# A change to a kernel

A Trainium2 kernel in Tile for eight cores. Each change is traced through the code before it is run; then its result is given, and at the end why.

## The inputs

From the reference program:

~~~python
kernel_name = 'mk_conv_seq_d1_conv_nchw512_372756'
_drawn_inputs = setup_float32
def setup_float32(seed: int = 0):
    np.random.seed(seed)
    _w = jnp.asarray
    def _rec_inputs():
        import jax
        import jax.numpy as jnp
        _gk = jax.random.key(0)
        x = 7.22e-05 + 1 * jax.random.normal(jax.random.fold_in(_gk, 1), (16, 512, 32, 32), jnp.float32)
        return x
    x = _rec_inputs()
    def _L0_conv_setup():
        import jax, jax.numpy as jnp
        import numpy as np
        NUM_GROUPS = 32
        EPS = 1e-06
        NUM_HEADS = 8
        def group_norm32(x, gamma, beta):
            b, c, h, w = x.shape
            xf = x.astype(jnp.float32).reshape(b, NUM_GROUPS, -1)
            mean = xf.mean(axis=-1, keepdims=True)
            var = xf.var(axis=-1, keepdims=True)
            xn = ((xf - mean) * jax.lax.rsqrt(var + EPS)).reshape(b, c, h, w)
            xn = xn * gamma[None, :, None, None] + beta[None, :, None, None]
            return xn.astype(x.dtype)
        key = jax.random.key(0)
        ks = jax.random.split(key, 4)
        b, c, h, w = (16, 512, 32, 32)
        x = jax.random.normal(ks[0], (b, c, h, w), dtype=jnp.float32)
        w_qkv = jax.random.normal(ks[1], (3 * c, c), dtype=jnp.float32) * (1.0 / np.sqrt(c))
        b_qkv = jnp.zeros((3 * c,), dtype=jnp.float32)
        w_proj = jax.random.normal(ks[2], (c, c), dtype=jnp.float32) * (1.0 / np.sqrt(c))
        b_proj = jnp.zeros((c,), dtype=jnp.float32)
        gamma = jnp.ones((c,), dtype=jnp.float32)
        beta = jnp.zeros((c,), dtype=jnp.float32)
        return {'x': x, 'w_qkv': w_qkv, 'b_qkv': b_qkv, 'w_proj': w_proj, 'b_proj': b_proj, 'gamma': gamma, 'beta': beta}
    _L0_conv_all = _L0_conv_setup()
    _L0_conv_in = {k: v for k, v in _L0_conv_all.items() if k in ('w_qkv', 'b_qkv', 'w_proj', 'b_proj', 'gamma', 'beta', )}
    del _L0_conv_all
    return {
        "x": x,
        "L0_conv_w_qkv": _L0_conv_in["w_qkv"],
        "L0_conv_b_qkv": _L0_conv_in["b_qkv"],
        "L0_conv_w_proj": _L0_conv_in["w_proj"],
        "L0_conv_b_proj": _L0_conv_in["b_proj"],
        "L0_conv_gamma": _L0_conv_in["gamma"],
        "L0_conv_beta": _L0_conv_in["beta"],
    }
def setup_float32(seed=0):
    import zlib
    import numpy as np
    out = dict(_drawn_inputs(seed))
    spreads = {'L0_conv_b_qkv': (0.0, 0.1),
     'L0_conv_b_proj': (0.0, 0.1),
     'L0_conv_gamma': (1.0, 0.2),
     'L0_conv_beta': (0.0, 0.1)}
    factors = {}
    for name, (base, spread) in spreads.items():
        noise = np.random.default_rng([zlib.crc32(name.encode()), seed]).standard_normal(out[name].shape)
        drawn = base * np.exp(spread * noise) if base else spread * noise
        out[name] = jnp.asarray(drawn.astype(out[name].dtype))
    for name, factor in factors.items():
        out[name] = (out[name] * factor).astype(out[name].dtype)
    return out
def setup_inputs():
    return {k: jnp.asarray(v).astype(jnp.bfloat16) for k, v in setup_float32(0).items()}
~~~

## The kernel

This version passes the check below.

~~~python
import concourse.bass as bass
import concourse.tile as tile
from concourse import mybir
from concourse.masks import make_identity
from concourse.libnrt import PhysicalAddress
from concourse.kernels.custom_comms.operand import get_peer_info
BF = mybir.dt.bfloat16
F32 = mybir.dt.float32
ACT = mybir.ActivationFunctionType
OP = mybir.AluOpType
ET = mybir.EngineType
L2P = {PhysicalAddress.from_phys(p).to_logical(): PhysicalAddress.from_phys(p) for p in range(128)}
NB = 2
NT = 4
HW = 1024
SCALE = 0.125
CYC = 3
RZ_LO = 1e-30
RZ_HI = 1e30
EPS = 1e-6
LAG1 = (14, 14, 14, 14, 14, 14, 13, 13, 12, 11, 10, 9, 8, 6, 4, 2)
SLICES = {0: [(0, 512), (512, 512)], 1: [(0, 512), (512, 256), (768, 256)]}
def input_shard_spec():
    return {"x": (("core_a", "core_b", "hbm"), None, None, None)}
class Step:
    __slots__ = ("b", "si", "n0", "ns", "pair", "ms", "unit")
class Unit:
    __slots__ = ("b", "si", "n0", "ns", "pair", "steps", "idx", "ptiles")
def build_units():
    units = []
    for b in range(NB):
        combos = []
        for si, (n0, ns) in enumerate(SLICES[b]):
            for pair in range(4):
                combos.append((si, n0, ns, pair))
        for si, n0, ns, pair in combos:
            u = Unit()
            u.b, u.si, u.n0, u.ns, u.pair, u.idx = b, si, n0, ns, pair, len(units)
            u.steps = []
            u.ptiles = {}
            units.append(u)
    steps = []
    for u in units:
        per = 512 // u.ns
        for m0 in range(0, 8, per):
            s = Step()
            s.b, s.si, s.n0, s.ns, s.pair, s.unit = u.b, u.si, u.n0, u.ns, u.pair, u
            s.ms = list(range(m0, m0 + per))
            u.steps.append(len(steps))
            steps.append(s)
    return units, steps
def kernel(tc, ins, outs):
    nc = tc.nc
    out = outs[0]
    x, wqkv, bqkv = ins["x"], ins["L0_conv_w_qkv"], ins["L0_conv_b_qkv"]
    wproj, bproj = ins["L0_conv_w_proj"], ins["L0_conv_b_proj"]
    gamma, beta = ins["L0_conv_gamma"], ins["L0_conv_beta"]
    units, steps = build_units()
    pieces = [(b, si, n0, ns) for b in range(NB) for si, (n0, ns) in enumerate(SLICES[b])]
    LAST = pieces[-1][:2]
    parts = [(p[0], p[1], p[3], c0, c1) for p in pieces for c0, c1 in ([(0, 2), (2, 4)] if p[0] == 1 else [(0, 4)])]
    SBLAND = [(1, 1), (1, 2)]
    NEAR = [(1, 2, 3), (4, 5, 6, 7)]
    land = {}
    for b, si, ns, c0, c1 in parts:
        for g in range(2):
            if (b, si) in SBLAND:
                continue
            land[b, si, c0, g] = nc.dram_tensor(f"land_{b}_{si}_{c0}_{g}", [len(NEAR[g]), (c1 - c0) * 128, ns], BF)
    redo = [nc.dram_tensor(f"redo_{b}", [8, 512, HW], BF) for b in range(NB)]
    from contextlib import ExitStack
    with ExitStack() as st:
        def pool(name, bufs=1, **kw):
            return st.enter_context(tc.tile_pool(name=name, bufs=bufs, **kw))
        const = pool("const")
        psS = pool("psS", 3, space=bass.MemoryType.PSUM)
        psM = pool("psM", 2, space=bass.MemoryType.PSUM)
        ppool = pool("ppool", 26)
        work = pool("work", 2)
        opool = pool("opool", 2)
        xs = [const.tile([128, NT, HW], BF, name=f"x{b}") for b in range(NB)]
        xn = [const.tile([128, NT, HW], BF, name=f"xn{b}") for b in range(NB)]
        wT = const.tile([128, NT, 1536], BF, name="wT")
        wpT = const.tile([128, NT, 512], BF, name="wpT")
        qk = [[const.tile([128, 2, HW], BF, name=f"qk{b}_{p}") for p in range(4)] for b in range(NB)]
        vv = [[const.tile([128, 8, 65], BF, name=f"v{b}_{m}") for m in range(8)] for b in range(NB)]
        ident = const.tile([128, 128], BF, name="ident")
        gmat = const.tile([128, 128], F32, name="gmat")
        par = const.tile([24, 128], BF, name="par")
        parT = const.tile([128, 24], F32, name="parT")
        bvb = const.tile([128, 512], BF, name="bvb")
        rzall = const.tile([128, 128], F32, name="rzall")
        def xsrc(b, t):
            return x[b, t * 128:(t + 1) * 128].rearrange("p h w -> p (h w)")
        for t in range(NT):
            nc.sync.dma_start(out=xs[0][:, t], in_=xsrc(0, t))
        nc.gpsimd.dma_start(out=par[0:4], in_=gamma.rearrange("(t p) -> t p", p=128))
        nc.gpsimd.dma_start(out=par[4:8], in_=beta.rearrange("(t p) -> t p", p=128))
        nc.gpsimd.dma_start(out=par[8:12], in_=bproj.rearrange("(t p) -> t p", p=128))
        nc.gpsimd.dma_start(out=par[12:24], in_=bqkv.rearrange("(t p) -> t p", p=128))
        for k in range(NT):
            nc.sync.dma_start(out=wT[:, k, 0:1024], in_=wqkv[0:1024, k * 128:(k + 1) * 128], transpose=True)
        for k in range(NT):
            nc.sync.dma_start(out=wT[:, k, 1024:1536], in_=wqkv[1024:1536, k * 128:(k + 1) * 128], transpose=True)
        for k in range(NT):
            nc.sync.dma_start(out=wpT[:, k, :], in_=wproj[:, k * 128:(k + 1) * 128], transpose=True)
        nc.sync.dma_start(out=bvb[:], in_=bqkv[1024:1536].rearrange("(a n) -> a n", a=1).to_broadcast([128, 512]))
        nc.sync.dma_start(out=xs[1][:], in_=x[1].rearrange("(t p) h w -> p t (h w)", p=128))
        st.enter_context(tc.manual_schedule(engines={ET.PE, ET.DVE, ET.Activation, ET.Pool}))
        make_identity(nc, ident[:])
        nc.gpsimd.memset(gmat[:], 1.0 / 16)
        nc.gpsimd.affine_select(out=gmat[:].rearrange("p (g j) -> p g j", j=16), in_=gmat[:].rearrange("p (g j) -> p g j", j=16),
                                pattern=[[-16, 8], [0, 16]], compare_op=OP.is_ge, fill=0.0, base=0, channel_multiplier=1)
        nc.gpsimd.affine_select(out=gmat[:].rearrange("p (g j) -> p g j", j=16), in_=gmat[:].rearrange("p (g j) -> p g j", j=16),
                                pattern=[[16, 8], [0, 16]], compare_op=OP.is_ge, fill=0.0, base=15, channel_multiplier=-1)
        for b in range(NB):
            for m in range(8):
                nc.gpsimd.memset(vv[b][m][:, :, 64:65], 1.0)
        def mm_tile(shape, dtype, name):
            return psM.tile(shape, dtype, name=name, tag="mm")
        wm = const.tile([128, 512], BF, name="wm")
        nc.vector.memset(wm[:], 0.0)
        epst = const.tile([128, 1], F32, name="epst")
        nc.vector.memset(epst[:], EPS)
        sq = const.tile([128, 1], F32, name="sq")
        nc.scalar.activation(sq[:], epst[:], ACT.Sqrt)
        def warm(n):
            wps = psS.tile([128, 2, 512], F32, name="wps", tag="s")
            for i in range(n):
                nc.tensor.matmul(wps[:, 0], wm[:, 0:128], wm[:], start=True, stop=True)
        warm(18)
        gT, bT, bpT, bqT = parT[:, 0:4], parT[:, 4:8], parT[:, 8:12], parT[:, 12:24]
        st2s = [const.tile([128, NT + 1, 2], F32, name=f"st2_{b}") for b in range(NB)]
        abt = [const.tile([128, 2, NT], F32, name=f"ab{b}") for b in range(NB)]
        def stat_tiles(b, halves):
            bss = {}
            for t, hs in halves:
                bss[t] = work.tile([128, 2, 6], F32, name=f"bs{t}")
                for h in hs:
                    nc.vector.bn_stats(bss[t][:, h], xs[b][:, t, h * 512:(h + 1) * 512])
            for t, hs in halves:
                nc.vector.bn_aggr(st2s[b][:, t], bss[t][:, 0:len(hs)].rearrange("p a f -> p (a f)"))
            for t, hs in halves:
                mt = st2s[b][:, t, 0:1]
                nc.vector.scalar_tensor_tensor(st2s[b][:, t, 1:2], mt, mt, st2s[b][:, t, 1:2], op0=OP.mult, op1=OP.add)
                if len(hs) == 1:
                    nc.vector.tensor_scalar(st2s[b][:, t], st2s[b][:, t], 0.5, None, op0=OP.mult)
        def stat_act(b, t, col, lo):
            junk = const.tile([128, HW], BF, name=f"junk{lo}", tag="junk")
            src = xs[b][:, t, lo:HW]
            nc.scalar.activation(junk[:, lo:HW], src, ACT.Identity, scale=1.0 / HW, accum_out=st2s[b][:, col, 0:1])
            nc.scalar.activation(junk[:, lo:HW], src, ACT.Square, scale=1.0 / 32, accum_out=st2s[b][:, col, 1:2])
        def stat_fin(b):
            st2 = st2s[b]
            gp = mm_tile([128, NT, 2], F32, "gp")
            nc.tensor.matmul(gp[:].rearrange("p t k -> p (t k)"), gmat[:], st2[:, 0:NT].rearrange("p t k -> p (t k)"), start=True, stop=(b == 1))
            if b == 0:
                nc.tensor.matmul(gp[:, NT - 1], gmat[:], st2[:, NT], start=False, stop=True)
            var = work.tile([128, NT], F32, name="var")
            gs = work.tile([128, NT, 2], F32, name="gs")
            nc.vector.tensor_copy(gs[:], gp[:])
            nc.vector.tensor_tensor(var[:], gs[:, :, 0], gs[:, :, 0], op=OP.mult)
            nc.vector.tensor_tensor(var[:], gs[:, :, 1], var[:], op=OP.subtract)
            rstd = work.tile([128, NT], F32, name="rstd")
            if b == 0:
                nc.vector.tensor_scalar(var[:], var[:], 0.0, None, op0=OP.max)
                nc.scalar.activation(rstd[:], var[:], ACT.Sqrt, bias=epst[:])
                ptp = mm_tile([128, 24], BF, "ptp")
                nc.tensor.transpose(ptp[:], par[:], ident[0:24, 0:24])
                nc.vector.tensor_copy(parT[:], ptp[:])
                warm(10)
                nc.vector.reciprocal(rstd[:], rstd[:])
            else:
                nc.vector.tensor_scalar(var[:], var[:], 0.0, EPS, op0=OP.max, op1=OP.add)
                ri = rstd[:].bitcast(mybir.dt.int32)
                nc.vector.tensor_scalar(ri, var[:].bitcast(mybir.dt.int32), 1, None, op0=OP.logical_shift_right)
                nc.vector.tensor_scalar(ri, ri, -1, 0x5F3759DF, op0=OP.mult, op1=OP.add)
                tmp = work.tile([128, NT], F32, name="tmp")
                for _ in range(3):
                    nc.gpsimd.tensor_tensor(tmp[:], rstd[:], rstd[:], op=OP.mult)
                    nc.gpsimd.tensor_tensor(tmp[:], tmp[:], var[:], op=OP.mult)
                    nc.gpsimd.tensor_scalar(tmp[:], tmp[:], -0.5, 1.5, op0=OP.mult, op1=OP.add)
                    nc.gpsimd.tensor_tensor(rstd[:], rstd[:], tmp[:], op=OP.mult)
            a, bb = abt[b][:, 0], abt[b][:, 1]
            eng = nc.vector if b == 0 else nc.gpsimd
            eng.tensor_tensor(a, rstd[:], gT, op=OP.mult)
            eng.tensor_tensor(bb, gs[:, :, 0], a, op=OP.mult)
            eng.tensor_tensor(bb, bT, bb, op=OP.subtract)
        def xnorm(b, t, h=None):
            a, bb = abt[b][:, 0], abt[b][:, 1]
            hs = slice(0, HW) if h is None else slice(h * 512, h * 512 + 512)
            if b == 0 and t == 1:
                nc.scalar.activation(xn[b][:, t, hs], xs[b][:, t, hs], ACT.Identity, bias=bb[:, t:t + 1], scale=a[:, t:t + 1])
            elif b == 0:
                nc.vector.tensor_scalar(xn[b][:, t, hs], xs[b][:, t, hs], a[:, t:t + 1], bb[:, t:t + 1], op0=OP.mult, op1=OP.add)
            else:
                nc.gpsimd.tensor_scalar(xn[b][:, t], xs[b][:, t], a[:, t:t + 1], bb[:, t:t + 1], op0=OP.mult, op1=OP.add)
        stat_act(0, 1, 1, 0)
        stat_act(0, 3, 4, 512)
        stat_tiles(0, [(0, (0, 1)), (2, (0, 1)), (3, (0,))])
        stat_fin(0)
        for h in range(2):
            for t in (0, 2, 3, 1):
                xnorm(0, t, h)
        KORD = (0, 2, 3, 1)
        def f_qk(b, pair, which, half):
            def go():
                ps = mm_tile([128, 512], F32, "qkps")
                ot = which * 4 + pair
                for k in KORD:
                    nc.tensor.matmul(ps[:], wT[:, k, ot * 128:(ot + 1) * 128], xn[b][:, k, half * 512:(half + 1) * 512],
                                     start=(k == KORD[0]), stop=(k == KORD[-1]))
                nc.vector.tensor_scalar(qk[b][pair][:, which, half * 512:(half + 1) * 512], ps[:], bqT[:, ot:ot + 1], None, op0=OP.add)
            return go
        def f_v(b, m):
            def go():
                ps = mm_tile([128, 512], F32, "vps")
                for k in range(NT):
                    nc.tensor.matmul(ps[:], xn[b][:, k, m * 128:(m + 1) * 128], wT[:, k, 1024:1536],
                                     start=(k == 0), stop=(k == NT - 1))
                nc.vector.tensor_tensor(vv[b][m][:, :, 0:64], ps[:].rearrange("p (h d) -> p h d", d=64),
                                        bvb[:].rearrange("p (h d) -> p h d", d=64), op=OP.add)
            return go
        o_tiles = {}
        oT_tiles = {}
        avs = {}
        zoff = [0]
        def f_av(u, es):
            nt = u.ns // 128
            ne = len(es)
            def go():
                av = mm_tile([128, 512], F32, "av")
                for q, e in enumerate(es):
                    for j in range(nt):
                        c = (q * nt + j) * 65
                        for m in range(8):
                            pt, off = u.ptiles[m]
                            nc.tensor.matmul(av[:, c:c + 65], pt[:, e, off + j * 128: off + (j + 1) * 128],
                                             vv[u.b][m][:, u.pair * 2 + e, :], start=(m == 0), stop=(m == 7))
                z0 = zoff[0]
                zoff[0] += ne * nt
                if es[0] == 0:
                    o_tiles[u.idx] = opool.tile([128, nt, 128], BF, name="o", tag="o")
                rz = rzall[:, z0:z0 + ne * nt].rearrange("p (e n a) -> p e n a", e=ne, a=1)
                avv = av[:, 0:ne * nt * 65].rearrange("p (e n d) -> p e n d", e=ne, d=65)
                nc.vector.reciprocal(rz, avv[:, :, :, 64:65])
                ov = o_tiles[u.idx][:, :, es[0] * 64:(es[-1] + 1) * 64].rearrange("p n (e d) -> p e n d", e=ne)
                nc.vector.tensor_tensor(ov, avv[:, :, :, 0:64], rz.to_broadcast([128, ne, nt, 64]), op=OP.mult)
            return go
        def f_tr(u):
            nt = u.ns // 128
            def go():
                key = (u.b, u.si)
                if key not in oT_tiles:
                    oT_tiles[key] = opool.tile([128, 4, u.ns], BF, name=f"oT{u.ns}", tag="oT")
                tp = mm_tile([128, u.ns], BF, "trps")
                for j in range(nt):
                    nc.tensor.transpose(tp[:, j * 128:(j + 1) * 128], o_tiles[u.idx][:, j], ident[:])
                nc.vector.tensor_copy(oT_tiles[key][:, u.pair], tp[:])
            return go
        y_tiles = {}
        def f_proj(b, si, n0, ns, ct):
            def go():
                key = (b, si)
                if ct == 0:
                    y_tiles[key] = opool.tile([128, NT, ns], BF, name=f"y{ns}", tag="y")
                ps = mm_tile([128, ns], F32, "pjps")
                for k in range(NT):
                    nc.tensor.matmul(ps[:], wpT[:, k, ct * 128:(ct + 1) * 128], oT_tiles[key][:, k], start=(k == 0), stop=(k == NT - 1))
                nc.vector.scalar_tensor_tensor(y_tiles[key][:, ct], ps[:], bpT[:, ct:ct + 1], xs[b][:, ct, n0:n0 + ns], op0=OP.add, op1=OP.add)
                if ct == NT - 1:
                    send(b, si, n0, ns, 2 * b, NT)
                elif b == 1 and ct == 1:
                    send(b, si, n0, ns, 0, 2)
            return go
        part_no = {(b, si, c0): i for i, (b, si, _, c0, _) in enumerate(parts)}
        for b, si, ns, c0, c1 in parts:
            for g in range(2):
                if (b, si) in SBLAND:
                    land[b, si, c0, g] = const.tile([128, len(NEAR[g]), c1 - c0, ns], BF, name=f"land_{b}_{si}_{c0}_{g}")
        flags = const.tile([1, 8, 16], F32, name="flags")
        cc = st.enter_context(tc.collective(replica_groups=[list(range(8))], shared_outs=[l[:] for l in land.values()] + [r[:] for r in redo] + [flags[:]],
                                            sems=2 * len(parts) + 1 + NB))
        first = [True]
        outr = out.rearrange("(q b) c h w -> b q c (h w)", b=NB)
        outv = out.rearrange("(q b) (t p) h w -> b p q t (h w)", b=NB, p=128)
        def send(b, si, n0, ns, c0, c1):
            recv = [cc.sems[2 * part_no[b, si, c0] + g] for g in range(2)]
            y = y_tiles[b, si]
            ld = [land[b, si, c0, g] for g in range(2)]
            for arm in tc.SwitchCoreId(engines=[ET.Pool, ET.SP], n=128):
                r = arm.logical % 8
                base = arm.logical - r
                if r != 0:
                    pi = get_peer_info(arm.pa, L2P[base])
                    g = 0 if r in NEAR[0] else 1
                    i = NEAR[g].index(r)
                    cc.remote_dma(ld[g][:, i] if (b, si) in SBLAND else ld[g][i].rearrange("(t p) n -> p t n", p=128), y[:, c0:c1], remote_sem=recv[g], pid=pi.peer_pid,
                                  routing_id=pi.peer_routing_id, dma_engine_mask=pi.peer_dma_mask)
                else:
                    if first[0]:
                        cc.wait_entry_barrier(synchronizes=[])
                    nc.sync.dma_start(out=outv[b][:, 0, c0:c1, n0:n0 + ns], in_=y[:, c0:c1])
                    for g in range(2):
                        tot = sum(bin(get_peer_info(L2P[base + q], arm.pa).peer_dma_mask).count("1") for q in NEAR[g])
                        cc.wait_inc(recv[g], tot, acquire=[ld[g][:]])
                        q0, q1 = NEAR[g][0], NEAR[g][-1] + 1
                        if (b, si) in SBLAND:
                            for ct in range(c0, c1):
                                nc.sync.dma_start(out=outv[b][:, q0:q1, ct, n0:n0 + ns], in_=ld[g][:, :, ct - c0])
                        else:
                            nc.sync.dma_start(out=outr[b][q0:q1, c0 * 128:c1 * 128, n0:n0 + ns], in_=ld[g][:])
            first[0] = False
        pre = []
        def last_pre(cts):
            b, si, n0, ns = pieces[-1]
            if LAST not in y_tiles:
                y_tiles[LAST] = opool.tile([128, NT, ns], BF, name="ylast", tag="y")
            for ct in cts:
                ps2 = mm_tile([128, 2, 256], F32, "pl") if ct == 2 else psS.tile([128, 2, 512], F32, name="pl", tag="s")
                pre.append(ps2[:, 0, 0:ns])
                nc.tensor.matmul(pre[ct], ident[:], xs[b][:, ct, n0:n0 + ns], start=True, stop=False)
                for k in range(3):
                    nc.tensor.matmul(pre[ct], wpT[:, k, ct * 128:(ct + 1) * 128], oT_tiles[LAST][:, k], start=False, stop=False)
        def last_fin():
            b, si, n0, ns = pieces[-1]
            y = y_tiles[LAST]
            for ct in range(NT):
                nc.tensor.matmul(pre[ct], wpT[:, 3, ct * 128:(ct + 1) * 128], oT_tiles[LAST][:, 3], start=False, stop=True)
                if ct % 2:
                    nc.scalar.activation(y[:, ct], pre[ct], ACT.Identity, bias=bpT[:, ct:ct + 1])
                    send(b, si, n0, ns, ct - 1, ct + 1)
                else:
                    nc.vector.tensor_scalar(y[:, ct], pre[ct], bpT[:, ct:ct + 1], None, op0=OP.add)
        MM = 0.263
        fill = []
        avq = []
        other = {}
        nsteps = len(steps)
        first_unit = {}
        for u in units:
            first_unit.setdefault((u.b, u.pair), u.steps[0])
        bstart = {0: 0, 1: min(u.steps[0] for u in units if u.b == 1)}
        vdone = [0, 0]
        def add(rel, dl, cost, fn, vb=None, rank=0):
            fill.append([rel, dl, len(fill), cost, fn, vb, rank])
        B1REL = 30
        half1 = {}
        for u in units:
            if u.n0 >= 512:
                half1.setdefault((u.b, u.pair), u.steps[0])
        for b in range(NB):
            for pair in range(4):
                st0 = first_unit[b, pair]
                for half in range(2):
                    for which in (1, 0):
                        if b == 0 and pair == 0 and half == 0:
                            continue
                        dl = half1[b, pair] - 3 if (half == 1 and which == 0) else st0 + 4 * half - 3
                        add(0 if b == 0 else B1REL, dl, 4 * MM, f_qk(b, pair, which, half))
            for m in range(8):
                add(0 if b == 0 else B1REL, bstart[b] + 10 + m, 4 * MM, f_v(b, m), b)
        lastu = {}
        for u in units:
            lastu[u.b, u.si] = u
            end = u.steps[-1] + 1
            nt = u.ns // 128
            n = len(u.steps)
            for es in ([(0, 1)] if nt <= 2 else [(0,), (1,)]):
                i = 4 * len(avq) + 3
                avq.append((end, i + (LAG1[(i - 67) // 4] if i >= 64 else max(16, min(24, 24 - (i - 16) * 8 // 24))), u, f_av(u, es), es[-1] == 1))
        for t in range(NT):
            other.setdefault(12 + 3 * t, []).append(lambda t=t: stat_tiles(1, [(t, (0, 1))]))
        other.setdefault(24, []).append(lambda: stat_fin(1))
        for t in range(NT):
            other.setdefault(25, []).append(lambda t=t: xnorm(1, t))
        S = {}
        def emit_qk(s):
            stp = steps[s]
            t = psS.tile([128, 2, 512], F32, name="s", tag="s")
            S[s] = t
            for i, m in enumerate(stp.ms):
                for e in range(2):
                    q = qk[stp.b][stp.pair]
                    nc.tensor.matmul(t[:, e, i * stp.ns:(i + 1) * stp.ns], q[64 * e:64 * e + 64, 1, m * 128:(m + 1) * 128],
                                     q[64 * e:64 * e + 64, 0, stp.n0:stp.n0 + stp.ns], start=True, stop=True)
        def emit_exp(s):
            stp = steps[s]
            p = ppool.tile([128, 2, 512], BF, name="p", tag="p")
            nc.scalar.activation(p[:], S[s][:], ACT.Exp, scale=SCALE)
            for i, m in enumerate(stp.ms):
                stp.unit.ptiles[m] = (p, i * stp.ns)
        PAV = 1.06
        PJ0 = (66, 84)
        future = {}
        for u in units:
            e = max(a[1] for a in avq if a[2] is u)
            future["tr", u.idx] = (e + 2, u.ns // 128 * 0.066)
            if lastu[u.b, u.si] is u:
                for ct in range(4):
                    future["pj", u.b, u.si, ct] = (PJ0[u.si] + 2 * ct if u.b == 0 else e + 4 + CYC * (ct // 2), 4 * MM * u.ns / 512)
        def rate(s):
            items = [(a[1], PAV) for a in avq] + [(f[1], f[3]) for f in fill] + list(future.values())
            items.sort()
            best, w = 0.0, 0.0
            for d, c in items:
                w += c
                best = max(best, w / max(1, (min(d, nsteps) - s) // CYC + 1))
            return best
        later = []
        def emit_av(s):
            _, _, u, fn, last = avq.pop(0)
            later.append((2, fn))
            if last:
                d, c = future.pop(("tr", u.idx))
                add(s + 1, s + CYC, c, f_tr(u), rank=4)
                if lastu[u.b, u.si] is u and (u.b, u.si) != LAST:
                    for ct in range(4):
                        d, c = future.pop(("pj", u.b, u.si, ct))
                        add(s + CYC + 1, d if u.b == 0 else s + 2 * CYC + CYC * (ct // 2), c, f_proj(u.b, u.si, u.n0, u.ns, ct), rank=3)
        for which in (1, 0):
            f_qk(0, 0, which, 0)()
        f0 = min((f for f in fill if f[0] <= 0), key=lambda f: (f[1], f[2]))
        fill.remove(f0)
        f0[4]()
        for q in range(CYC):
            emit_qk(q)
        budget = 0.0
        for c0 in range(0, nsteps, CYC):
            cyc = range(c0, min(nsteps, c0 + CYC))
            s = cyc[-1]
            for q in cyc:
                emit_exp(q)
            budget = min(budget, 0.6) + rate(s)
            for q in cyc:
                for fn in other.pop(q, []):
                    fn()
            while True:
                cand = [f for f in fill if f[0] <= s]
                f = min(cand, key=lambda f: (f[1], f[2])) if cand else None
                a = avq[0] if avq and avq[0][0] <= c0 + 1 and vdone[avq[0][2].b] == 8 else None
                if f is not None and (f[1] <= s or (budget >= f[3] * 0.5 and not (a and a[1] <= f[1]))):
                    fill.remove(f)
                    if f[5] is not None:
                        vdone[f[5]] += 1
                    later.append((f[6], f[4]))
                    budget -= f[3]
                elif a is not None and (a[1] <= s or budget >= PAV / 2):
                    emit_av(s)
                    budget -= PAV
                else:
                    break
            for _, fn in sorted(later, key=lambda it: it[0]):
                fn()
            later.clear()
            for q in range(s + 1, min(nsteps, s + 1 + CYC)):
                emit_qk(q)
        assert len(avq) <= 1 and all(f[3] < 0.4 for f in fill), (len(avq), fill)
        for f in sorted(fill, key=lambda f: (f[1], f[2])):
            f[4]()
        fill.clear()
        last_pre((0, 1, 2))
        while avq:
            emit_av(nsteps)
        for _, fn in later:
            fn()
        last_pre((3,))
        for f in fill:
            f[4]()
        last_fin()
        g1 = const.tile([128, 128], F32, name="g1")
        g2 = const.tile([128, 128], F32, name="g2")
        gs = const.tile([128, 1], F32, name="gsum")
        ones = const.tile([128, 1], F32, name="ones")
        mine = const.tile([1, 16], F32, name="mine")
        tot = const.tile([1, 1], F32, name="tot")
        toti = const.tile([1, 1], mybir.dt.int32, name="toti")
        nc.vector.memset(ones[:], 1.0)
        nc.vector.tensor_scalar(g1[:], rzall[:], RZ_LO, None, op0=OP.is_ge)
        nc.vector.scalar_tensor_tensor(g2[:], rzall[:], RZ_HI, g1[:], op0=OP.is_le, op1=OP.mult)
        nc.vector.tensor_reduce(gs[:], g2[:], axis=mybir.AxisListType.X, op=OP.add)
        cnt = mm_tile([1, 1], F32, "cnt")
        nc.tensor.matmul(cnt[:], gs[:], ones[:], start=True, stop=True)
        nc.vector.tensor_copy(mine[:], cnt[:].to_broadcast([1, 16]))
        fsem = cc.sems[2 * len(parts)]
        inc = cc.remote_dma_broadcast_einops(flags[:], mine[:], remote_sem=fsem, repeat="R p f -> S p R f")
        cc.wait_inc(fsem, inc, acquire=[flags[:]])
        nc.vector.tensor_reduce(tot[:], flags[:, :, 0], axis=mybir.AxisListType.X, op=OP.add)
        nc.vector.tensor_copy(toti[:], tot[:])
        good = nc.values_load(toti[0:1, 0:1], min_val=0, max_val=8 * 128 * 128)
        def slow(b):
            y = xn[b]
            with tc.For_i(0, HW, 128) as n0:
                oT = opool.tile([128, 4, 128], BF, name="oTs", tag="oT")
                for pair in range(4):
                    o = opool.tile([128, 1, 128], BF, name="os", tag="o")
                    qs = work.tile([128, 128], BF, name="qs")
                    nc.vector.tensor_copy(qs[:], qk[b][pair][:, 0, bass.ds(n0, 128)])
                    for e in range(2):
                        h = slice(64 * e, 64 * e + 64)
                        sc = psS.tile([128, 2, 512], F32, name="sc", tag="s")
                        for m in range(2):
                            nc.tensor.matmul(sc[:, m], qs[h], qk[b][pair][h, 1, m * 512:(m + 1) * 512], start=True, stop=True)
                        scf = sc[:].rearrange("p a f -> p (a f)")
                        mx = work.tile([128, 1], F32, name="mx")
                        nc.vector.tensor_reduce(mx[:], scf, axis=mybir.AxisListType.X, op=OP.max)
                        nc.vector.tensor_scalar(mx[:], mx[:], -SCALE, None, op0=OP.mult)
                        p = ppool.tile([128, 2, 512], BF, name="ps", tag="p")
                        pf = p[:].rearrange("p a f -> p (a f)")
                        nc.scalar.activation(pf, scf, ACT.Exp, scale=SCALE, bias=mx[:])
                        pt = mm_tile([128, 8, 128], BF, "pts")
                        for m in range(8):
                            nc.tensor.transpose(pt[:, m], pf[:, m * 128:(m + 1) * 128], ident[:])
                        pts = ppool.tile([128, 8, 128], BF, name="ptsb", tag="p")
                        nc.vector.tensor_copy(pts[:], pt[:])
                        av = mm_tile([128, 512], F32, "avs")
                        for m in range(8):
                            nc.tensor.matmul(av[:, 0:65], pts[:, m], vv[b][m][:, pair * 2 + e, :], start=(m == 0), stop=(m == 7))
                        rz = work.tile([128, 1], F32, name="rzs")
                        nc.vector.reciprocal(rz[:], av[:, 64:65])
                        nc.vector.tensor_scalar(o[:, 0, h], av[:, 0:64], rz[:], None, op0=OP.mult)
                    tp = mm_tile([128, 128], BF, "tps")
                    nc.tensor.transpose(tp[:], o[:, 0], ident[:])
                    nc.vector.tensor_copy(oT[:, pair], tp[:])
                for ct in range(NT):
                    ps = mm_tile([128, 128], F32, "pjs")
                    for k in range(NT):
                        nc.tensor.matmul(ps[:], wpT[:, k, ct * 128:(ct + 1) * 128], oT[:, k], start=(k == 0), stop=(k == NT - 1))
                    nc.vector.scalar_tensor_tensor(y[:, ct, bass.ds(n0, 128)], ps[:], bpT[:, ct:ct + 1], xs[b][:, ct, bass.ds(n0, 128)], op0=OP.add, op1=OP.add)
            recv = cc.sems[2 * len(parts) + 1 + b]
            for arm in tc.SwitchCoreId(engines=[ET.Pool, ET.SP], n=128):
                r = arm.logical % 8
                base = arm.logical - r
                if r != 0:
                    pi = get_peer_info(arm.pa, L2P[base])
                    cc.remote_dma(redo[b][r].rearrange("(t p) n -> p t n", p=128), y[:], remote_sem=recv, pid=pi.peer_pid,
                                  routing_id=pi.peer_routing_id, dma_engine_mask=pi.peer_dma_mask)
                else:
                    tot_r = sum(bin(get_peer_info(L2P[base + q], arm.pa).peer_dma_mask).count("1") for q in range(1, 8))
                    nc.sync.dma_start(out=outv[b][:, 0], in_=y[:])
                    cc.wait_inc(recv, tot_r, acquire=[redo[b][:]])
                    nc.sync.dma_start(out=outr[b][1:8], in_=redo[b][1:8])
        with tc.If(good != 8 * 128 * 128, preferred_fallthrough_block=False):
            for b in range(NB):
                slow(b)
~~~

## The check

Each version is built for the chip and then run in the instruction-level simulator with its race detector on. The run must end, and the outputs must be finite and agree with the reference within bounds. A version can fail by a data race, a semaphore race, a deadlock, NaN or inf, wrong values, a read of memory that it has not written, or a refusal by the build. The simulator fills memory that was never written with NaN and refuses most reads of bytes that still belong to an earlier tile. Tile gives a tile its slot at its first write; tiles of one tag take their slots in the order in which the code first writes them, while other ready work may be reordered; a deadlock over slots is found when the kernel is built.

## Change 1, to the kernel above

~~~diff
--- before.py
+++ after.py
@@ -228,15 +228,13 @@
         def f_av(u, es):
             nt = u.ns // 128
             ne = len(es)
-            def go():
-                av = mm_tile([128, 512], F32, "av")
-                for q, e in enumerate(es):
-                    for j in range(nt):
-                        c = (q * nt + j) * 65
-                        for m in range(8):
-                            pt, off = u.ptiles[m]
-                            nc.tensor.matmul(av[:, c:c + 65], pt[:, e, off + j * 128: off + (j + 1) * 128],
-                                             vv[u.b][m][:, u.pair * 2 + e, :], start=(m == 0), stop=(m == 7))
+            groups = [(q, e, j) for q, e in enumerate(es) for j in range(nt)]
+            def mm(av, q, e, j, m, start, stop):
+                c = (q * nt + j) * 65
+                pt, off = u.ptiles[m]
+                nc.tensor.matmul(av[:, c:c + 65], pt[:, e, off + j * 128: off + (j + 1) * 128],
+                                 vv[u.b][m][:, u.pair * 2 + e, :], start=start, stop=stop)
+            def evac(av):
                 z0 = zoff[0]
                 zoff[0] += ne * nt
                 if es[0] == 0:
@@ -246,6 +244,22 @@
                 nc.vector.reciprocal(rz, avv[:, :, :, 64:65])
                 ov = o_tiles[u.idx][:, :, es[0] * 64:(es[-1] + 1) * 64].rearrange("p n (e d) -> p e n d", e=ne)
                 nc.vector.tensor_tensor(ov, avv[:, :, :, 0:64], rz.to_broadcast([128, ne, nt, 64]), op=OP.mult)
+            def go():
+                av = mm_tile([128, 512], F32, "av")
+                for g in groups:
+                    for m in range(8):
+                        mm(av, *g, m, m == 0, m == 7)
+                evac(av)
+            def tail(between):
+                av = mm_tile([128, 512], F32, "av")
+                for m0, m1, fn in ((0, 4, between[0]), (4, 6, between[1]), (6, 8, None)):
+                    for m in range(m0, m1):
+                        for g in groups:
+                            mm(av, *g, m, m == 0 and g == groups[0], m == 7)
+                    if fn:
+                        fn()
+                evac(av)
+            go.tail = tail
             return go
         def f_tr(u):
             nt = u.ns // 128
@@ -311,17 +325,18 @@
                         else:
                             nc.sync.dma_start(out=outr[b][q0:q1, c0 * 128:c1 * 128, n0:n0 + ns], in_=ld[g][:])
             first[0] = False
-        pre = []
+        pre = {}
         def last_pre(cts):
             b, si, n0, ns = pieces[-1]
             if LAST not in y_tiles:
                 y_tiles[LAST] = opool.tile([128, NT, ns], BF, name="ylast", tag="y")
             for ct in cts:
                 ps2 = mm_tile([128, 2, 256], F32, "pl") if ct == 2 else psS.tile([128, 2, 512], F32, name="pl", tag="s")
-                pre.append(ps2[:, 0, 0:ns])
-                nc.tensor.matmul(pre[ct], ident[:], xs[b][:, ct, n0:n0 + ns], start=True, stop=False)
+                pre[ct] = ps2[:, 0, 0:ns]
+                if ct % 2:
+                    nc.tensor.matmul(pre[ct], ident[:], xs[b][:, ct, n0:n0 + ns], start=True, stop=False)
                 for k in range(3):
-                    nc.tensor.matmul(pre[ct], wpT[:, k, ct * 128:(ct + 1) * 128], oT_tiles[LAST][:, k], start=False, stop=False)
+                    nc.tensor.matmul(pre[ct], wpT[:, k, ct * 128:(ct + 1) * 128], oT_tiles[LAST][:, k], start=(k == 0 and ct % 2 == 0), stop=False)
         def last_fin():
             b, si, n0, ns = pieces[-1]
             y = y_tiles[LAST]
@@ -331,7 +346,7 @@
                     nc.scalar.activation(y[:, ct], pre[ct], ACT.Identity, bias=bpT[:, ct:ct + 1])
                     send(b, si, n0, ns, ct - 1, ct + 1)
                 else:
-                    nc.vector.tensor_scalar(y[:, ct], pre[ct], bpT[:, ct:ct + 1], None, op0=OP.add)
+                    nc.vector.scalar_tensor_tensor(y[:, ct], pre[ct], bpT[:, ct:ct + 1], xs[b][:, ct, n0:n0 + ns], op0=OP.add, op1=OP.add)
         MM = 0.263
         fill = []
         avq = []
@@ -417,7 +432,7 @@
                 if lastu[u.b, u.si] is u and (u.b, u.si) != LAST:
                     for ct in range(4):
                         d, c = future.pop(("pj", u.b, u.si, ct))
-                        add(s + CYC + 1, d if u.b == 0 else s + 2 * CYC + CYC * (ct // 2), c, f_proj(u.b, u.si, u.n0, u.ns, ct), rank=3)
+                        add(s + CYC + 1 + (CYC if u.b and ct > 1 else 0), d if u.b == 0 else s + 2 * CYC + CYC * (ct // 2), c, f_proj(u.b, u.si, u.n0, u.ns, ct), rank=3)
         for which in (1, 0):
             f_qk(0, 0, which, 0)()
         f0 = min((f for f in fill if f[0] <= 0), key=lambda f: (f[1], f[2]))
@@ -432,18 +447,21 @@
             for q in cyc:
                 emit_exp(q)
             budget = min(budget, 0.6) + rate(s)
+            vready = [v == 8 for v in vdone]
+            tr_done = False
             for q in cyc:
                 for fn in other.pop(q, []):
                     fn()
             while True:
-                cand = [f for f in fill if f[0] <= s]
+                cand = [f for f in fill if f[0] <= s and not (f[6] == 4 and tr_done)]
                 f = min(cand, key=lambda f: (f[1], f[2])) if cand else None
-                a = avq[0] if avq and avq[0][0] <= c0 + 1 and vdone[avq[0][2].b] == 8 else None
+                a = avq[0] if avq and avq[0][0] <= c0 + 1 and vready[avq[0][2].b] else None
                 if f is not None and (f[1] <= s or (budget >= f[3] * 0.5 and not (a and a[1] <= f[1]))):
                     fill.remove(f)
                     if f[5] is not None:
                         vdone[f[5]] += 1
                     later.append((f[6], f[4]))
+                    tr_done = tr_done or f[6] == 4
                     budget -= f[3]
                 elif a is not None and (a[1] <= s or budget >= PAV / 2):
                     emit_av(s)
@@ -455,15 +473,15 @@
             later.clear()
             for q in range(s + 1, min(nsteps, s + 1 + CYC)):
                 emit_qk(q)
-        assert len(avq) <= 1 and all(f[3] < 0.4 for f in fill), (len(avq), fill)
+        assert len(avq) == 1, (len(avq), fill)
         for f in sorted(fill, key=lambda f: (f[1], f[2])):
             f[4]()
         fill.clear()
-        last_pre((0, 1, 2))
-        while avq:
-            emit_av(nsteps)
-        for _, fn in later:
-            fn()
+        last_pre((0, 2))
+        fn = avq[0][3]
+        emit_av(nsteps)
+        later.clear()
+        fn.tail((lambda: last_pre((1,)), None))
         last_pre((3,))
         for f in fill:
             f[4]()
~~~

### Trace

1. Hunks in order.
   - `f_av` is split into `mm`, `evac`, `go` and `tail`. It touches tag "mm" (psM, two slots of one bank), tag "o" (opool, two slots) and `rzall`.
   - `last_pre` keeps `pre` in a dict and drops the identity matmul for even `ct`.
   - `last_fin` adds `xs` on VectorE for even `ct`.
   - In `emit_av`, batch-1 projections with `ct > 1` are released CYC later.
   - The cycle loop gains `vready` and `tr_done`, so at most one rank-4 item (a transpose) is queued per cycle.
   - The ending asserts `len(avq) == 1` and calls `fn.tail`, with `last_pre((1,))` inside it.

2. `tail` and the written-bits. The last unit has ns=256, so nt=2 and there are four groups at columns 0, 65, 130 and 195 of one bank. Only `m == 0 and g == groups[0]` starts. That start clears the whole bank over the four quadrants, so the other three groups overwrite at m=0 and add from m=1. The Trainium skill's PSUM page gives this as one of the two idioms for groups sharing a bank, with disjoint columns, which holds here. By its start and the written bits, the accumulation is sound.

3. `last_pre` and `last_fin`. Even `ct` starts at k=0, odd `ct` starts at the identity matmul, and k=3 stops in `last_fin`. `scalar_tensor_tensor` reads one PSUM tensor, a [128,1] scalar and `xs` in SBUF, which is legal; the residual enters once either way. Slots: ct 0, 1 and 3 take the three "s" slots; ct 2 and `av` take the two "mm" slots; the closing `f_tr` takes av's slot after `evac`. Nothing is stuck here.

4. `assert len(avq) == 1`. There are 128 steps, and the last cycle has c0=126, s=127. The last entry has end 128 > 127, so it stays. Entry 30 has end 124 and deadline 123+4=127, so it is forced at s=127 at the latest. Exactly one remains.

5. Can `tr_done` build a backlog of transposes, and what holds their `o` tiles? Entries 24 to 31 of `avq` are one per unit (units 12 to 19), and each opens a new "o" tile. Ends of entries 24 to 27: 100, 104, 108, 112. Deadlines: 111, 114, 117, 120. Entry 23 (second half of unit 11) has end 96 and deadline 108.

6. The budget. Summed by deadline, the work up to 90 is about 74 over 30 cycles, or 2.47 a cycle, the tightest prefix. So by s=89 the work due by 90 is about done, with a carry c roughly between -0.5 and 0.5. Then, in deadline order:
   - s=92: a qk (1.05) and entry 19.
   - s=95: a transpose, a qk, entry 20.
   - s=98: a qk, entry 21.
   - s=101: a transpose, entry 22, the last qk.

   The rates are about 2.24, 2.37, 2.16 and 2.16, against that spending of 8.96, so c is nearly unchanged.

7. s=104, c0=102. About 19.3 of work remains over 9 cycles, so the rate is 2.14. Entry 23 goes (1.06), leaving 1.08+c. Entry 24 has end 100 ≤ 103 and passes `budget >= PAV / 2`, so it goes too. If the last qk slipped from 101, the capped carry still lets both go. Two units finish in one cycle: o(11) and o(12) fill both "o" slots. Both transposes get rel 105 and dl 107. Projections ct 0 and 1 of piece (1,0) get rel 108, dl 110.

8. s=107. tr(11) is chosen; `not (f[6] == 4 and tr_done)` holds back tr(12). Entry 25 (unit 13, end 104 ≤ 106) goes. `sorted(later, key=lambda it: it[0])` puts av (rank 2) before tr (rank 4). The evacuation into o(13) waits for tr(11) to free o(11). PE reaches tr(11) right after the av matmuls, using the other "mm" slot, so this cycle gets through. It leaves o(12) and o(13) live, with tr(12) not yet written in the code. About 0.84+c is unspent and capped at 0.6.

9. s=110, c0=108. Items due by 110 are tr(12), tr(13) and two projections, about 2.37 over one cycle, so the rate is 2.37 and the budget about 2.97. tr(12) and the projections are forced, leaving about 0.73. tr(13) is held by `tr_done`. Entry 26 (unit 14, end 108 ≤ 109) passes 0.73 ≥ 0.53. The emitted order is av(14), pj0, pj1, tr(12).

10. Can that order run on two "mm" slots and two "o" slots? `manual_schedule` covers PE and DVE, so code order holds on each.
    - PE: av(14) fills "mm" slot A, pj0 fills slot B, and pj1 needs A or B back.
    - DVE: after the reciprocal, the `tensor_tensor` of av(14) is the first write of o(14). Both "o" slots are held by o(12) and o(13), so it waits for tr(12).
    - Slot A is read by that blocked `tensor_tensor`. Slot B is read by pj0's `scalar_tensor_tensor`, behind it on DVE. Neither slot returns.
    - PE stands at pj1, and tr(12) is behind it.

    DVE waits for PE's tr(12), and PE waits for DVE. This is a closed cycle. Without `tr_done`, tr(12) would have been written at s=107.

11. What if the carry is low enough (c below about -0.44) that entry 26 misses s=110? At s=113 tr(13) and the two later projections consume the budget. At s=116 entries 26 and 27 both go. tr(14) is written at 119 and tr(15) at 122. At 122 the piece (1,1) projections (rel 120, dl 122) sort before tr(15), rank 3 before 4. They would read `oT_tiles[key][:, 3]` before its first write. That branch fails as well.

12. `vready` only delays an av until all eight V tiles were queued in an earlier cycle. The `ct > 1` delay moves a send later but keeps the order of sends, and no semaphore count changes. Both close.

13. Weighing. By its start and the written bits, the arithmetic of the tail is sound. The fault is the one-transpose cap against two "o" slots and two "mm" slots. The most likely cycle is s=110, where av(14) waits for a transpose written behind two projections. The budget was followed approximately, so a schedule that slips past is possible, with the unwritten `oT` read as the next risk. The forecast is a slot deadlock, found at build.

Verdict before the run: it deadlocks (chance of passing: 22 in 100).

### Result

The version deadlocked.

~~~text
concourse.bass_interp.DeadlockException: Deadlock detected!
Tile o_2702 (needed by I-2704, InstTensorTensor from kernel.py::246) is waiting for a slot of tag 'o' (without tag= or offset=, a tile's tag is its name) of pool 'opool' (bufs=2); all of that tag's slots are held by o_2582, o_2639.
Tile pjps_2712 (needed by I-2713, InstMatmult from kernel.py::283) is waiting for a slot of tag 'mm' of pool 'psM' (bufs=2); all of that tag's slots are held by av_2669, pjps_2706.
If the tiles on a line above must be live at the same time, raise bufs= for their tag or give some of them another tag.
Core 0, ins I-2711, InstTensorScalarPtr from kernel.py::284 deadlocked waiting for instruction I-2704, InstTensorTensor from kernel.py::246 to start in instruction I-2711
Core 0, ins I-2714, InstMatmult from kernel.py::283 deadlocked waiting for instruction I-2713, InstMatmult from kernel.py::283 to start in instruction I-2714
Core 0, ins I-2715, InstMatmult from kernel.py::283 deadlocked waiting for instruction I-2714, InstMatmult from kernel.py::283 to start in instruction I-2715
Core 0, ins I-2717, InstTensorScalarPtr from kernel.py::284 deadlocked waiting for instruction I-2716, InstMatmult from kernel.py::283 to complete in instruction I-2717
Core 0, ins I-2717, InstTensorScalarPtr from kernel.py::284 deadlocked waiting for instruction I-2711, InstTensorScalarPtr from kernel.py::284 to start in instruction I-2717
Core 0, ins I-2718, BassTileSwitchBlock from kernel.py::305 deadlocked waiting for instruction I-2711, InstTensorScalarPtr from kernel.py::284 to complete in instruction I-2718
Core 0, ins I-2718, BassTileSwitchBlock from kernel.py::305 deadlocked waiting for instruction I-2717, InstTensorScalarPtr from kernel.py::284 to complete in instruction I-2718
Core 0, ins I-2913, InstMatmult from kernel.py::272 deadlocked waiting for instruction I-2713, InstMatmult from kernel.py::283 to start in instruction I-2913
Core 0, ins I-2913, InstMatmult from kernel.py::27
~~~

## Why change 1 failed

Another version passed the same check. Against the failing version:

~~~diff
--- before.py
+++ after.py
@@ -78,6 +78,7 @@
         ppool = pool("ppool", 26)
         work = pool("work", 2)
         opool = pool("opool", 2)
+        oopool = pool("oopool", 3)
         xs = [const.tile([128, NT, HW], BF, name=f"x{b}") for b in range(NB)]
         xn = [const.tile([128, NT, HW], BF, name=f"xn{b}") for b in range(NB)]
         wT = const.tile([128, NT, 1536], BF, name="wT")
@@ -238,7 +239,7 @@
                 z0 = zoff[0]
                 zoff[0] += ne * nt
                 if es[0] == 0:
-                    o_tiles[u.idx] = opool.tile([128, nt, 128], BF, name="o", tag="o")
+                    o_tiles[u.idx] = oopool.tile([128, nt, 128], BF, name="o", tag="o")
                 rz = rzall[:, z0:z0 + ne * nt].rearrange("p (e n a) -> p e n a", e=ne, a=1)
                 avv = av[:, 0:ne * nt * 65].rearrange("p (e n d) -> p e n d", e=ne, d=65)
                 nc.vector.reciprocal(rz, avv[:, :, :, 64:65])
@@ -255,7 +256,7 @@
                 for m0, m1, fn in ((0, 4, between[0]), (4, 6, between[1]), (6, 8, None)):
                     for m in range(m0, m1):
                         for g in groups:
-                            mm(av, *g, m, m == 0 and g == groups[0], m == 7)
+                            mm(av, *g, m, m == 0 and g == groups[0], m == 7 and g == groups[-1])
                     if fn:
                         fn()
                 evac(av)
@@ -511,7 +512,7 @@
             with tc.For_i(0, HW, 128) as n0:
                 oT = opool.tile([128, 4, 128], BF, name="oTs", tag="oT")
                 for pair in range(4):
-                    o = opool.tile([128, 1, 128], BF, name="os", tag="o")
+                    o = oopool.tile([128, 1, 128], BF, name="os", tag="o")
                     qs = work.tile([128, 128], BF, name="qs")
                     nc.vector.tensor_copy(qs[:], qk[b][pair][:, 0, bass.ds(n0, 128)])
                     for e in range(2):
~~~

The rule, from the check and the message: a tile's first write waits for a slot of its tag, and a slot returns only after the old tile's readers are done. `f[6] == 4 and tr_done` lets one transpose per cycle into `later`, while two units can finish in one cycle. The transpose that frees an "o" tile therefore slips behind a later unit's av and two projections.

The message shows the cycle. I-2704, av_2669's normalisation, needs o_2702, but o_2582 and o_2639 hold both "o" slots. I-2711, which would release pjps_2706, stands behind I-2704. Both "mm" slots are thus held, and I-2713, the first matmul of pjps_2712, waits. I-2913, the `nc.tensor.transpose` of `f_tr`, stands behind I-2713; it is likely the reader of o_2582.

The 32 instructions from av_2669 to o_2702, and the too-short gaps before it, fit three successive 256-column units, likely 12, 13 and 14.

The first kernel also has two "o" slots. There nothing capped transposes, so a due one was written in its cycle.

`oopool = pool("oopool", 3)` and the tile taken from it cure this: o_2702 gets a third slot, and the vector queue goes on to I-2711. The cap remains.

On a chip. The build stops while the instructions are being ordered, so no program exists and nothing reaches a chip.

The trace in hindsight. The forecast was right, by the true cause. Step 10 decided it: o(12) and o(13) hold "o", av(14) and pj0 hold "mm", pj1 waits, and tr(12) is behind. The message has the same shape, and the switch block after I-2717 fits ct 1 of batch 1.

One claim in step 6 is false: the prefix up to 90 is not the tightest at the start. At s=2 the twelve items due by 16 cost 12.62 over five cycles, or 2.52 a cycle. The forecast does not rest on it. Its spending of 8.96 is 8.98, which changes nothing. Recounted: 128 steps; 74.06 over 30 cycles gives 2.47; 19.28 over 9 gives 2.14; at s=110, 2.37 + 0.6 leaves 0.73, above 0.53.

The result settles the carry left open in step 6: entry 26 went at s=110, likely. Step 11's second fault belonged to the other branch. The passing version keeps the same selection code, so its order is the same and does not reach that branch.

To carry over. When a change caps or delays the work that frees a tile, count the tiles of that tag alive in the worst cycle against `bufs`. Then check whether the freeing instruction stands, in its engine's order, behind one that needs a slot held by the blocked work.
